# Rebalancing the prologue between the Vector and GpSimd queues: normalisation of the second token chunk, the head-variance chain and the first tile sum

A Trainium2 kernel in raw Bass, reviewed for correctness before it was run.

## The reference

~~~python
import numpy as np
import jax
import jax.numpy as jnp
def _softmax(x, axis=-1):
    return jax.nn.softmax(x, axis=axis)
def _gelu(x):
    return jax.nn.gelu(x, approximate=True)
def _silu(x):
    return jax.nn.silu(x)
def _sigmoid(x):
    return jax.nn.sigmoid(x)
def _layernorm(x, axis=-1, eps=1e-05):
    m = jnp.mean(x, axis=axis, keepdims=True)
    v = jnp.var(x, axis=axis, keepdims=True)
    return (x - m) / jnp.sqrt(v + eps)
def _scatter_add(tgt, idx, src, axis=0):
    return tgt.at[idx].add(src)
def _segment_sum(src, seg, n):
    return jax.ops.segment_sum(src, seg, n)
kernel_name = 'mk_cond_seq_d1_seqx_r2_a3c5b6'
def setup_inputs(seed: int=0):
    np.random.seed(seed)
    _w = jnp.asarray
    def _rec_inputs():
        import jax
        import jax.numpy as jnp
        _rk = jax.random.key(seed)
        x = -0.0003482 + 1 * jax.random.normal(jax.random.fold_in(_rk, 1), (2, 2048, 576), jnp.float32)
        _lenS = 2048 - jax.random.randint(jax.random.fold_in(_rk, 7), (2,), 0, max(1, 2048 // 4) + 1, jnp.int32)
        _lenS2 = 2048 - jax.random.randint(jax.random.fold_in(_rk, 8), (2,), 0, max(1, 2048 // 4) + 1, jnp.int32)
        cond_1152 = 0.00257642 + 1.0011 * jax.random.normal(jax.random.fold_in(_rk, 11), (2, 576), jnp.float32)
        return (x, cond_1152)
    x, cond_1152 = _rec_inputs()
    def _L0_cond_setup():
        import jax, jax.numpy as jnp
        import numpy as np
        H = 576
        NH = 16
        HD = H // NH
        MLP = int(H * 4.0)
        EPS = 1e-06
        def _ln(z, scale=None):
            m = jnp.mean(z, axis=-1, keepdims=True)
            v = jnp.mean(jnp.square(z - m), axis=-1, keepdims=True)
            y = (z - m) * jax.lax.rsqrt(v + EPS)
            if scale is not None:
                y = y * scale
            return y
        key = jax.random.key(seed)
        ks = jax.random.split(key, 16)
        B, N = (16, 512)
        x = jax.random.normal(ks[0], (B, N, H), dtype=jnp.float32)
        c = jax.random.normal(ks[1], (B, H), dtype=jnp.float32)
        def xav(k, fan_in, fan_out):
            lim = np.sqrt(6.0 / (fan_in + fan_out))
            return jax.random.uniform(k, (fan_in, fan_out), jnp.float32, -lim, lim)
        w_mod = 0.02 * jax.random.normal(ks[2], (H, 6 * H), dtype=jnp.float32)
        b_mod = 0.02 * jax.random.normal(ks[3], (6 * H,), dtype=jnp.float32)
        w_qkv = xav(ks[4], H, 3 * H)
        b_qkv = jnp.zeros((3 * H,), jnp.float32)
        g_q = jnp.ones((HD,), jnp.float32)
        g_k = jnp.ones((HD,), jnp.float32)
        w_proj = xav(ks[5], H, H)
        b_proj = jnp.zeros((H,), jnp.float32)
        w1 = xav(ks[6], H, MLP)
        b1 = jnp.zeros((MLP,), jnp.float32)
        w2 = xav(ks[7], MLP, H)
        b2 = jnp.zeros((H,), jnp.float32)
        return dict(x=x, c=c, w_mod=w_mod, b_mod=b_mod, w_qkv=w_qkv, b_qkv=b_qkv, g_q=g_q, g_k=g_k, w_proj=w_proj, b_proj=b_proj, w1=w1, b1=b1, w2=w2, b2=b2)
    _L0_cond_all = _L0_cond_setup()
    _L0_cond_in = {k: v for k, v in _L0_cond_all.items() if k in ('w_mod', 'b_mod', 'w_qkv', 'b_qkv', 'g_q', 'g_k', 'w_proj', 'b_proj', 'w1', 'b1', 'w2', 'b2')}
    del _L0_cond_all
    return {'x': x, 'cond_1152': cond_1152, 'L0_cond_w_mod': _L0_cond_in['w_mod'], 'L0_cond_b_mod': _L0_cond_in['b_mod'], 'L0_cond_w_qkv': _L0_cond_in['w_qkv'], 'L0_cond_b_qkv': _L0_cond_in['b_qkv'], 'L0_cond_g_q': _L0_cond_in['g_q'], 'L0_cond_g_k': _L0_cond_in['g_k'], 'L0_cond_w_proj': _L0_cond_in['w_proj'], 'L0_cond_b_proj': _L0_cond_in['b_proj'], 'L0_cond_w1': _L0_cond_in['w1'], 'L0_cond_b1': _L0_cond_in['b1'], 'L0_cond_w2': _L0_cond_in['w2'], 'L0_cond_b2': _L0_cond_in['b2']}
def reference(x, cond_1152, L0_cond_w_mod, L0_cond_b_mod, L0_cond_w_qkv, L0_cond_b_qkv, L0_cond_g_q, L0_cond_g_k, L0_cond_w_proj, L0_cond_b_proj, L0_cond_w1, L0_cond_b1, L0_cond_w2, L0_cond_b2):
    import jax
    import jax.numpy as jnp
    def _L0_cond_ref(x, c, w_mod, b_mod, w_qkv, b_qkv, g_q, g_k, w_proj, b_proj, w1, b1, w2, b2):
        import jax, jax.numpy as jnp
        import numpy as np
        H = 576
        NH = 16
        HD = H // NH
        MLP = int(H * 4.0)
        EPS = 1e-06
        def _ln(z, scale=None):
            m = jnp.mean(z, axis=-1, keepdims=True)
            v = jnp.mean(jnp.square(z - m), axis=-1, keepdims=True)
            y = (z - m) * jax.lax.rsqrt(v + EPS)
            if scale is not None:
                y = y * scale
            return y
        B, N, _ = x.shape
        mod = jax.nn.swish(c) @ w_mod + b_mod
        sh_msa, sc_msa, g_msa, sh_mlp, sc_mlp, g_mlp = jnp.split(mod, 6, axis=1)
        xn = _ln(x) * (1 + sc_msa[:, None, :]) + sh_msa[:, None, :]
        qkv = xn @ w_qkv + b_qkv
        qkv = qkv.reshape(B, N, 3, NH, HD).transpose(2, 0, 3, 1, 4)
        q, k, v = (qkv[0], qkv[1], qkv[2])
        q = _ln(q, g_q)
        k = _ln(k, g_k)
        attn = jax.nn.softmax(jnp.einsum('bhqd,bhkd->bhqk', q, k) * HD ** (-0.5), axis=-1)
        o = jnp.einsum('bhqk,bhkd->bhqd', attn, v)
        o = o.transpose(0, 2, 1, 3).reshape(B, N, H) @ w_proj + b_proj
        x = x + g_msa[:, None, :] * o
        xn2 = _ln(x) * (1 + sc_mlp[:, None, :]) + sh_mlp[:, None, :]
        h = jax.nn.gelu(xn2 @ w1 + b1, approximate=True)
        x = x + g_mlp[:, None, :] * (h @ w2 + b2)
        return x
    x = _L0_cond_ref(x, cond_1152, L0_cond_w_mod, L0_cond_b_mod, L0_cond_w_qkv, L0_cond_b_qkv, L0_cond_g_q, L0_cond_g_k, L0_cond_w_proj, L0_cond_b_proj, L0_cond_w1, L0_cond_b1, L0_cond_w2, L0_cond_b2)
    return x
_drawn_inputs = setup_inputs
def setup_inputs(seed=0):
    import zlib
    import numpy as np
    out = dict(_drawn_inputs(seed))
    spreads = {'L0_cond_b_qkv': (0.0, 0.33),
     'L0_cond_g_q': (1.0, 0.6),
     'L0_cond_g_k': (1.0, 0.6),
     'L0_cond_b_proj': (0.0, 0.289),
     'L0_cond_b1': (0.0, 0.361),
     'L0_cond_b2': (0.0, 0.329)}
    factors = {'L0_cond_b_mod': 4.309}
    for name, (base, spread) in spreads.items():
        noise = np.random.default_rng([zlib.crc32(name.encode()), seed]).standard_normal(out[name].shape)
        drawn = base * np.exp(spread * noise) if base else spread * noise
        out[name] = jnp.asarray(drawn.astype(out[name].dtype))
    for name, factor in factors.items():
        out[name] = (out[name] * factor).astype(out[name].dtype)
    return out
~~~

## The kernel before

This version passed the check below.

Parts that the change does not touch are left out, as marked.

~~~python
import concourse.bass as bass
import numpy as np
from concourse import mybir
from collections import namedtuple
from contextlib import ExitStack
F32 = mybir.dt.float32
F32R = mybir.dt.float32r
F16 = mybir.dt.float16
BF16 = mybir.dt.bfloat16
I32 = mybir.dt.int32
ALU = mybir.AluOpType
ACT = mybir.ActivationFunctionType
AX = mybir.AxisListType
B, N, H = 2, 2048, 576
NH = 16
HD = H // NH
MLP = 4 * H
EPS = 1e-6
P = 128
KF = H // P
KT = H - KF * P
KC = KF + 1
CH = 512
TPC = CH // P
NCH = N // CH
NT = N // P
GH = 4
NG = NH // GH
GW = GH * HD
QK = 2 * GH
VW = 2 * HD + 1
VP = VW + 1
RW = HD + 1
RP = RW + 1
SW = 3 * HD + 1
SP = 112
FT = MLP // P
HALF = H // 2
WS = 64.0
STEPS = NT // 2
UNITS = GH * NCH
LAG = 3
NP = 4
SAFE = 64.0
OT = 2
OS = 3 * 16
# ... lines 47 to 51 left out
class Start:
    AHEAD = 2
    SLICED = KC + 1
    COLS = 3 * GW
    def __init__(self, nc, ctx, keep, place, ps, wq, xhi, x, c, w_mod, b_mod, w_qkv, b_qkv, g_q, g_k, b2, gates_dram):
        sb = lambda n, s, d, at: place("st_" + n, s, d, at)
        sem = lambda n: ctx.enter_context(nc.semaphore("st_" + n))
# ... lines 59 to 206 left out
    def scale_gates(self, act, free):
        act.wait_ge(free, 3)
        act.wait_ge(self.rows_taken, 2)
        act.activation(self.gate_rows[:, 0, :], self.rows[1][:, 0:H], ACT.Copy, scale=1.0 / WS).then_inc(self.gates_ready, 1)
    def bias_gate(self, dve):
        dve.wait_ge(self.rows_taken, 2)
        dve.wait_ge(self.b2_loaded, 16)
        self.nc.vector.tensor_tensor(self.gate_rows[96:P, 1, :], self.rows[1][96:P, 0:H], self.b2_rows[96:P, :], ALU.mult).then_inc(self.gates_ready, 1)
    def centre(self, dve, g):
        nc, mean = self.nc, self.mean[g]
        whole = self.stage[g][:, :, 0:2 * GW].rearrange("p k (e d) -> p k e d", d=HD)
        dve.wait_ge(self.landed[g], 16 * 7)
        nc.vector.tensor_reduce(mean.rearrange("p (k e) -> p k e", e=8), whole, AX.X, ALU.add).then_inc(self.mean_ready, 1)
        dve.wait_ge(self.mean_ready, g + 1)
        nc.vector.scalar_tensor_tensor(out=whole, in0=bcast(mean.rearrange("p (k e) -> p k e", e=8), 3, HD), scalar=-1.0 / HD, in1=whole,
                                       op0=ALU.mult, op1=ALU.add).then_inc(self.centred, 1)
    def cut_high(self, act, g):
        st, cols = self.stage[g], self.group_cols(g)
        act.wait_ge(self.centred, g + 1)
        act.activation(self.wq[:, 0:KF, cols], st[:, 0:KF, :], ACT.Copy, scale=WS).then_inc(self.high, 1)
    def cut_high_tail(self, act, g):
        st, cols = self.stage[g], self.group_cols(g)
# ... lines 229 to 233 left out
        act.activation(self.wq[0:KT + 1, 9, cols], st[0:KT + 1, KC, :], ACT.Copy, scale=WS)
        act.activation(self.bias_hi[96:97], st[96:97, KC, :], ACT.Copy, scale=WS).then_inc(self.high, 1)
    def lower(self, out, src, hi):
        return self.nc.vector.scalar_tensor_tensor(out=out, in0=src, scalar=WS, in1=hi, op0=ALU.mult, op1=ALU.subtract)
# ... lines 238 to 248 left out
    def sum_word(self, dve, n, i):
        if n or i:
            dve.wait_ge(self.w_mean, n * self.SLICED + i)
        dve.wait_ge(self.w_loaded, 16 * 8 * (n + 1))
        self.nc.vector.tensor_reduce(self.lone[:, :], self.word[n][i][:, 0:2 * GW].rearrange("p (e d) -> p e d", d=HD), AX.X, ALU.add).then_inc(self.w_sum, 1)
    def centre_word(self, pool, n, i):
        m, heads = n * self.SLICED + i, self.word[n][i][:, 0:2 * GW].rearrange("p (e d) -> p e d", d=HD)
# ... lines 256 to 261 left out
    def high_word(self, act, n, i):
        cols, word, wq = self.group_cols(self.AHEAD + n), self.word[n][i], self.wq
        act.wait_ge(self.w_centred, n * self.SLICED + i + 1)
        if i < KF:
            last = act.activation(wq[:, i, cols], word, ACT.Copy, scale=WS)
        elif i == KF:
            act.activation(wq[0:KT, 8, cols], word[0:KT], ACT.Copy, scale=WS)
            last = act.activation(self.word_hi[n][KT:P], word[KT:P], ACT.Copy, scale=WS)
        else:
            act.wait_ge(self.w_low, n * self.SLICED + i)
            act.activation(wq[0:KT + 1, 9, cols], word[0:KT + 1], ACT.Copy, scale=WS)
            last = act.activation(self.word_hi[n][96:97], word[96:97], ACT.Copy, scale=WS)
        last.then_inc(self.w_high, 1)
    def low_word(self, dve, n, i):
# ... lines 276 to 283 left out
        last.then_inc(self.w_low, 1)
def split_products(xhi, xlo, w, tokens, cols, bias=True):
    for k in range(KF):
        yield xhi[:, k, tokens], w[:, k, cols]
        yield xhi[:, k, tokens], w[:, KF + k, cols]
        yield xlo[:, k, tokens], w[:, k, cols]
    yield xhi[:, KF, tokens], w[:, 8, cols]
    if bias:
        yield xlo[0:97, KF, tokens], w[0:97, 9, cols]
    else:
        yield xlo[:, KF, tokens], w[:, 8, cols]
def attention_mlp(nc, keep, place, x, c, w_mod, b_mod, w_qkv, b_qkv, g_q, g_k, b2, sums_dram, den_dram, rden_dram, mods_dram, out, halves,
                  w_proj, b_proj, w1, b1, w2, gates_dram):
    with ExitStack() as ctx:
        sem = lambda n: ctx.enter_context(nc.semaphore("at_" + n))
        xf = x.rearrange("b n h -> (b n) h")
        GROUPS = B * NG
        TILES = (GROUPS - 1) * NT
        STATS_IN, RSTD_IN, HATS_IN = NG - 4, NG - 3, NG - 2
        LATE_FROM = 9
        HOLE = 11 * P
        HAT_GROUPS, HAT_FIRST, HAT_TRIPLES, HAT_SPLIT = (HATS_IN, HATS_IN + 1), (0, 6, 10), (5, 3), 3
        PARTS = ((0, 0, 4, 2, 0), (1, 0, 4, 4, 1), (2, 0, 2, 5, 2), (2, 2, 4, 6, 3), (3, 0, 1, 7, 4), (3, 1, 2, 8, 4), (3, 2, 3, 9, 5), (3, 3, 4, 10, 5))
        RAWS, STORED = 10, (4, 4, 2, 2, 2, 2)
        sb = lambda n, s, d, at: place("at_" + n, s, d, at)
        wq = sb("wq", [P, 10, 3 * H], F16, 0)
        xhi = sb("xhi", [P, KC, N], F16, 34560)
        xlo = sb("xlo", [P, KC, N], F16, 55040)
        qk_even = sb("qk_even", [P, QK, N], F16, 75520)
        v32 = sb("v32", [P, 2 * NT, GH, HD], F32, 108288)
        qk_odd = sb("qk_odd", [P, QK, N], F16, 126720)
        stk = sb("stk", [P, 2, TPC, QK, P], F16, 126720)
        sq = sb("sq", [P, TPC, 2 * GW], F32, 143104)
        xc = sb("xc", [P, 2, TPC, QK, HD], F32, 147712)
        p = sb("p", [P, NP, 2 * CH], F32, 159488)
        plo = sb("plo", [P, NP, 2 * CH], F32R, 175872)
        xin = sb("xin", [P, 2 * TPC, H], F32, 159488)
        y = sb("y", [P, TPC, KC * P], F32, 177920)
        aff = sb("aff", [P, 2, CH], F32, 188160)
        v16 = sb("v16", [P, 2, NT, VP], F16, 192256)
        vr = sb("vr", [P, 2, NT, RP], F32R, 196992)
        oT = sb("oT", [VW, CH], F32, 201856)
        tstk = sb("tstk", [P, QK, P], F16, 203904)
        txc = sb("txc", [P, QK, HD], F32, 205952)
        xy = sb("xy", [P, KC * P], F32, 207104)
        nmv = sb("nmv", [P, NT, 2], F32, 209664)
        nrstd = sb("nrstd", [P, 2, NT], F32, 209792)
        tssq = sb("tssq", [P, 2, QK], F32, 209920)
        diag = sb("diag", [P, P], F16, 209984)
        nmax = sb("nmax", [P, 1], F32, 210240)
        mv = sb("mv", [P, TPC, 2], F32, 210272)
        rstd = sb("rstd", [P, 2, TPC], F32, 210304)
        ssq = sb("ssq", [P, 2, 2, TPC * QK], F32, 210336)
        stats = sb("stats", [P, TPC, 2, 6], F32, 210848)
        nstats = stats[:, 0, :, :]
        pgate = keep.gate[:, 16:20]
        qkT = (qk_even, qk_odd)
        ps = ctx.enter_context(nc.psum_tensor("at_ps", [P, 8, 512], F32))
# ... lines 342 to 347 left out
        x_loaded = [sem("x_loaded0"), sem("x_loaded1")]
        stats_ready, mv_ready, var_ready, rstd_ready, y_ready = sem("stats"), sem("mv"), sem("var"), sem("rstd"), sem("y")
        xt_ready, aff_ready, xhi_ready, xlo_ready = sem("xt"), sem("aff"), sem("xhi"), sem("xlo")
        qkv_ready, raw_ready = sem("qkv"), sem("raw")
        sq_ready, ssq_ready, msq_ready, hrstd_ready = sem("sq"), sem("ssq"), sem("msq"), sem("hrstd")
        yn_ready, yg_ready, high_ready, low_ready = sem("yn"), sem("yg"), sem("high"), sem("low")
        tq_stored = [sem(f"tq_stored{n}") for n in range(len(STORED))]
        scores_ready, exp_done, plo_ready, pv_done = sem("scores"), sem("exp"), sem("plo"), sem("pv")
        oT_ready, oT_stored = sem("oT"), sem("oT_stored")
        t_mm, t_sq, t_ssq, t_msq, t_rstd, t_yn, t_yg, t_high, t_low, t_stored = (
            sem("t_" + n) for n in ("mm", "sq", "ssq", "msq", "rstd", "yn", "yg", "high", "low", "stored"))
        n_loaded, n_stats, n_mv, n_var, n_rstd = (sem("n_" + n) for n in ("loaded", "stats", "mv", "var", "rstd"))
        n_rows, n_hole, n_scaled, n_hat, n_hi, n_lo, n_turned = (
            sem("n_" + n) for n in ("rows", "hole", "scaled", "hat", "hi", "lo", "turned"))
        w_loaded, w_high, w_low, w_stored = sem("w_loaded"), sem("w_high"), sem("w_low"), sem("w_stored")
        SLICED = NG
        SLICES = Mlp.SLICES
# ... lines 365 to 390 left out
        def _(sp):
            def load_x(t):
                if t >= 2:
                    sp.wait_ge(y_ready, t - 1)
                sp.dma_start(xin[:, (t % 2) * TPC:(t % 2 + 1) * TPC, :],
                             xf[t * CH:(t + 1) * CH, :].rearrange("(i p) n -> p i n", p=P)).then_inc(x_loaded[t % 2], 16)
# ... lines 397 to 423 left out
            for stored, tiles in zip(tq_stored, STORED):
                sp.wait_ge(stored, 16 * tiles)
            def store_sums(G, u):
                U = G * UNITS + u
# ... lines 428 to 441 left out
            def unit(G, u):
                U = G * UNITS + u
# ... lines 444 to 507 left out
        def _(pool):
            gate = lambda n: pool.tensor_tensor(pgate[:, n:n + 1], keep.eps[:, 0:1], keep.eps[:, 0:1], ALU.add)
            def head(Hh):
                part, h = (Hh // GH) % 2, Hh % GH
# ... lines 512 to 518 left out
                pool.tensor_tensor(v16[:, Hh % 2, :, RW:VW], v, v16[:, Hh % 2, :, 0:HD], ALU.subtract).then_inc(head_ready, 1)
            def head_of(n, t0, t1):
                v, tiles = v32[:, t0:t1, 0, :], slice(t0, t1)
                pool.wait_ge(raw_ready, RAWS if t1 == NT else 2 * t1 // TPC)
                gate(2)
                pool.tensor_copy(vr[:, 0, tiles, 0:HD], v)
                pool.tensor_copy(v16[:, 0, tiles, 0:HD], v).then_inc(first_head, 1)
                pool.wait_ge(first_head, 2 * n + 1)
                gate(1)
                pool.tensor_tensor(v16[:, 0, tiles, RW:VW], v, v16[:, 0, tiles, 0:HD], ALU.subtract).then_inc(first_head, 1)
            def tile_power(X):
                pool.wait_ge(t_msq, X + 1)
                pool.tensor_tensor(tssq[:, 1, :], tssq[:, 1, :], keep.power[:, 0:QK], ALU.pow).then_inc(t_rstd, 1)
            def rstd_of(t):
                pool.wait_ge(mv_ready, t + 1)
                pool.tensor_tensor(rstd[:, 0, :], mv[:, :, 1], keep.eps[:, 0:TPC], ALU.add).then_inc(var_ready, 1)
                pool.wait_ge(var_ready, t + 1)
                pool.tensor_tensor(rstd[:, 1, :], rstd[:, 0, :], keep.power[:, 0:TPC], ALU.pow).then_inc(rstd_ready, 1)
            def power(m):
                t, i0, i1 = PARTS[m][0:3]
                cols = slice(i0 * QK, i1 * QK)
                pool.wait_ge(ssq_ready, m + 1)
                pool.tensor_tensor(ssq[:, t % 2, 1, cols], ssq[:, t % 2, 0, cols], keep.head_eps[:, cols], ALU.add).then_inc(msq_ready, 1)
                pool.wait_ge(msq_ready, m + 1)
                pool.tensor_tensor(ssq[:, t % 2, 1, cols], ssq[:, t % 2, 1, cols], keep.power[:, cols], ALU.pow).then_inc(hrstd_ready, 1)
            pool.memset(keep.ident[:, :], 0.0).then_inc(start.ident_zero, 1)
            pool.memset(keep.ident16[:, :], 0.0).then_inc(start.ident_zero, 1)
            pool.memset(keep.power[:, :], -0.5)
            pool.memset(keep.eps[:, :], EPS)
            pool.memset(keep.head_eps[:, :], HD * EPS * WS * WS)
            pool.memset(keep.ones16[:, :], 1.0).then_inc(start.ident_zero, 1)
            pool.wait_ge(start.ident_zero, 3)
            for m in (keep.ident, keep.ident16):
                last = pool.affine_select(out=m[:, :], in_=m[:, :], compare_op=ALU.not_equal, fill=1.0,
                                          base=0, pattern=[[-1, P]], channel_multiplier=1)
            last.then_inc(start.ident_done, 1)
            rstd_of(0)
            for k in range(KC):
                pool.wait_ge(aff_ready, k + 1)
                pool.tensor_copy(xhi[:, k, 0:CH], aff[:, k % 2, :]).then_inc(xhi_ready, 1)
            rstd_of(1)
            rstd_of(2)
            power(0)
            pool.wait_ge(start.low, 2)
            pool.memset(v16[:, :, :, HD:HD + 1], 1.0)
            pool.memset(vr[:, :, :, HD:HD + 1].bitcast(F32), 1.0).then_inc(start.ones_ready, 1)
            rstd_of(3)
            pool.wait_ge(start.rows_ready, 2)
            for a in range(2):
                pool.memset(stk[:, a, :, 0:GH, 0:1], 0.0)
                pool.memset(stk[:, a, :, GH:QK, 0:1], 1.0)
                pool.memset(stk[:, a, :, :, SW:P], 0.0).then_inc(start.stk_ready, 1)
            power(1)
            head_of(0, 0, NT // 2)
            for m in range(2, len(PARTS)):
                power(m)
            tile_power(0)
            head_of(1, NT // 2, NT)
            for U in range(GROUPS * UNITS):
                G, u = U // UNITS, U % UNITS
                if U == RSTD_IN * UNITS:
                    pool.wait_ge(n_mv, NT + 1)
                    pool.tensor_tensor(nrstd[:, 0, :], nmv[:, :, 1], keep.eps[:, 0:1].broadcast_to([P, NT]), ALU.add).then_inc(n_var, 1)
                    pool.wait_ge(n_var, 1)
                    pool.tensor_tensor(nrstd[:, 1, :], nrstd[:, 0, :], keep.power[:, 0:NT], ALU.pow).then_inc(n_rstd, 1)
                if (G in HAT_GROUPS and u == 0) or (G == HATS_IN and u == LATE_FROM):
                    n = 2 if G > HATS_IN else int(u == LATE_FROM)
                    pool.wait_ge(n_rows, 16 * (1, 3, 4)[n])
                    if n < 2:
                        pool.memset(hat_lo[n][:, H:KC * P], 1.0)
                    pool.tensor_scalar(scale_row[n], scale_row[n], 1.0, None, ALU.add).then_inc(n_hole, 1)
                if U + 1 < TILES:
                    tile_power(U + 1)
# ... lines 592 to 599 left out
        def _(act):
# ... lines 601 to 604 left out
            def tile_high_again():
                act.copy(tstk[:, 0:GH, 1 + 2 * HD:SW], txc[:, 0:GH, :])
                act.copy(tstk[:, GH:QK, 1 + HD:1 + 2 * HD], txc[:, GH:QK, :]).then_inc(t_high, 1)
            def tile_v(X, row):
                act.wait_ge(t_mm, X + 1)
                act.activation(v32[:, bass.ds(row, 1), :, :].rearrange("p a h d -> p (a h d)"), tile_bank(X, 2 * GW, 3 * GW),
                               ACT.Copy, scale=1.0 / WS)
            def tile_square(X):
                act.wait_ge(t_low, X + 1)
# ... lines 614 to 624 left out
            def word_high(i):
                act.wait_ge(w_loaded, 16 * i + 16)
                act.wait_ge(w_stored, 32 * i + 32)
                act.activation(word_hi, word, ACT.Copy, scale=WS).then_inc(w_high, 1)
            def unit(G, u, sliced=False):
                U = G * UNITS + u
                at_end = isinstance(u, int) and u == UNITS - 1
                first = isinstance(u, int) and U == 0
                X = U + 1
# ... lines 634 to 678 left out
            def raw(n):
# ... lines 680 to 685 left out
                act.activation(v32[:, t * TPC + i0:t * TPC + i1, :, :].rearrange("p i h d -> p i (h d)"),
                               ps[:, i0:i1, 2 * GW:3 * GW], ACT.Copy, scale=1.0 / WS).then_inc(raw_ready, 1)
            def square(m):
                t, i0, i1, raws, _ = PARTS[m]
                act.wait_ge(raw_ready, raws)
                if m:
                    act.wait_ge(ssq_ready, m)
                act.activation(sq[:, i0:i1, :], xc[:, t % 2, i0:i1, :, :].rearrange("p i e d -> p i (e d)"), ACT.Square).then_inc(sq_ready, 1)
            def high(m):
                t, i0, i1 = PARTS[m][0:3]
# ... lines 696 to 702 left out
                act.copy(part[:, :, 0:GH, 1 + 2 * HD:SW], heads[:, :, 0:GH, :])
                act.copy(part[:, :, GH:QK, 1 + HD:1 + 2 * HD], heads[:, :, GH:QK, :]).then_inc(high_ready, 1)
            act.dma_start(start.gain2[:, 0, :], bcast(g_q, 0, P)).then_inc(start.small_loaded, 16)
            act.dma_start(start.gain2[:, 1, :], bcast(g_k, 0, P)).then_inc(start.small_loaded, 16)
# ... lines 707 to 790 left out
        def _(dve):
            def tile_sum(X):
                dve.wait_ge(t_sq, X + 1)
                nc.vector.tensor_reduce(tssq[:, 0, :], txc[:, :, :], AX.X, ALU.add).then_inc(t_ssq, 1)
                dve.wait_ge(t_ssq, X + 1)
                nc.vector.tensor_scalar_add(tssq[:, 1, :], tssq[:, 0, :], HD * EPS * WS * WS).then_inc(t_msq, 1)
            def tile_normal(X):
                dve.wait_ge(t_rstd, X + 1)
# ... lines 799 to 807 left out
            def word_lower(i):
                dve.wait_ge(w_high, i + 1)
                nc.vector.scalar_tensor_tensor(out=word_lo, in0=word, scalar=WS, in1=word_hi, op0=ALU.mult, op1=ALU.subtract).then_inc(w_low, 1)
            def stats_row(G, u, s):
                half = UNITS // 2
# ... lines 813 to 824 left out
            def hat_shifted(n, r):
                dve.wait_ge(n_scaled, r + 1)
                nc.vector.scalar_tensor_tensor(out=halved(xy[:, 0:H]), in0=halved(xy[:, 0:H]), scalar=nrstd[:, 1, r:r + 1], in1=shift_row[n],
                                               op0=ALU.mult, op1=ALU.add).then_inc(n_hat, 1)
            def hat_lower(n, r):
                dve.wait_ge(n_hi, r + 1)
                nc.vector.tensor_tensor(hat_lo[n][:, 0:H], xy[:, 0:H], hat_hi[n][:, 0:H], ALU.subtract).then_inc(n_lo, 1)
            def unit(G, u, sliced=False):
                U = G * UNITS + u
                at_end = isinstance(u, int) and u == UNITS - 1
                first = isinstance(u, int) and U == 0
                X = U + 1
                tail, fresh = G < GROUPS - 1, G < GROUPS - 2 or (G == GROUPS - 2 and not at_end)
                for s in range(STEPS):
# ... lines 839 to 850 left out
                    if fresh and s == 4:
                        tile_sum(X)
                    r = stats_row(G, u, s)
                    if r is not None and s % 4 == 0:
# ... lines 855 to 884 left out
            nc.vector.memset(tstk[:, 0:GH, 0:1], 0.0)
            nc.vector.memset(tstk[:, GH:QK, 0:1], 1.0)
            nc.vector.memset(tstk[:, :, SW:P], 0.0)
            for n, (s_, credit) in enumerate(((exp_done, 2), (pv_done, 1), (oT_ready, OT), (oT_stored, OS * OT), (g_max, 1),
                                               (t_stored, 16), (t_high, 1), (t_yn, 1), (t_low, 1), (n_mv, 1), (n_lo, 1), (n_turned, 32))):
                nc.vector.memset(keep.gate[:, n:n + 1], 0.0).then_inc(s_, credit)
            nc.vector.memset(keep.gate[:, 22:23], 0.0).then_inc(w_stored, 32)
            rest.credits()
            def stats_of(t):
                dve.wait_ge(x_loaded[t % 2], 16 * (t // 2 + 1))
                if t:
                    dve.wait_ge(mv_ready, t)
                    dve.wait_ge(y_ready, t)
                nc.vector.memset(keep.gate[:, 23:24], 0.0)
                for i in range(TPC):
                    for h in range(2):
                        last = nc.vector.bn_stats(stats[:, i, h, :], xin[:, (t % 2) * TPC + i, h * HALF:(h + 1) * HALF])
                last.then_inc(stats_ready, 1)
                dve.wait_ge(stats_ready, t + 1)
                nc.vector.memset(keep.gate[:, 20:21], 0.0)
                for i in range(TPC):
                    last = nc.vector.bn_aggr(mv[:, i, :], stats[:, i, :, :].rearrange("p a b -> p (a b)"))
                last.then_inc(mv_ready, 1)
            def normalise(t):
                dve.wait_ge(rstd_ready, t + 1)
                if t:
                    dve.wait_ge(xt_ready, t * KC)
                for i in range(TPC):
                    for c0, c1, at in ((0, H, 0), (KF * P, H, H)):
                        last = nc.vector.tensor_scalar(y[:, i, at:at + c1 - c0], xin[:, (t % 2) * TPC + i, c0:c1], mv[:, i, 0:1],
                                                       rstd[:, 1, i:i + 1], ALU.subtract, ALU.mult)
                last.then_inc(y_ready, 1)
            def low_x(t, k):
                n, rows = t * KC + k, P if k < KF else KT
                dve.wait_ge(xhi_ready, n + 1)
                nc.vector.tensor_tensor(xlo[0:rows, k, t * CH:(t + 1) * CH], aff[0:rows, n % 2, :],
                                        xhi[0:rows, k, t * CH:(t + 1) * CH], ALU.subtract).then_inc(xlo_ready, 1)
            def sum_of(m):
                t, i0, i1 = PARTS[m][0:3]
                dve.wait_ge(sq_ready, m + 1)
                nc.vector.tensor_reduce(ssq[:, t % 2, 0, i0 * QK:i1 * QK], sq[:, i0:i1, :].rearrange("p i (e d) -> p i e d", e=QK), AX.X, ALU.add).then_inc(ssq_ready, 1)
            def normal(m):
                t, i0, i1 = PARTS[m][0:3]
                dve.wait_ge(hrstd_ready, m + 1)
                heads = xc[:, t % 2, i0:i1, :, :].rearrange("p i e d -> p (i e) d")
                nc.vector.scalar_tensor_tensor(out=heads, in0=heads, scalar=HD ** 0.5, in1=bcast(ssq[:, t % 2, 1, i0 * QK:i1 * QK], 2, HD),
                                               op0=ALU.mult, op1=ALU.mult).then_inc(yn_ready, 1)
                dve.wait_ge(yn_ready, m + 1)
                queries = xc[:, t % 2, i0:i1, 0:GH, :]
                nc.vector.tensor_tensor(queries, queries, bcast(bcast(keep.gain[:, :], 1, GH), 1, i1 - i0), ALU.mult).then_inc(yg_ready, 1)
            def low(m):
                t, i0, i1 = PARTS[m][0:3]
                part = stk[:, t % 2, i0:i1, :, :]
                dve.wait_ge(high_ready, 2 * m + 1)
                for e, at in ((0, 1 + HD), (GH, 1 + 2 * HD)):
                    last = nc.vector.tensor_tensor(part[:, :, e:e + GH, at:at + HD], xc[:, t % 2, i0:i1, e:e + GH, :],
                                                   part[:, :, e:e + GH, 1:1 + HD], ALU.subtract)
                last.then_inc(low_ready, 1)
            start.silu(dve)
            stats_of(0)
            start.centre(dve, 0)
            normalise(0)
            start.cut_low(dve, 0)
            start.cut_low_tail(dve, 0)
            stats_of(1)
            for k in range(KC):
                low_x(0, k)
            normalise(1)
            start.centre(dve, 1)
            start.gains(dve)
            low_x(1, 0)
            low_x(1, 1)
            stats_of(2)
            low_x(1, 2)
            low_x(1, 3)
            low_x(1, 4)
            normalise(2)
            sum_of(0)
            stats_of(3)
            low_x(2, 0)
            low_x(2, 1)
            start.cut_low(dve, 1)
            start.cut_low_tail(dve, 1)
            low_x(2, 2)
            low_x(2, 3)
            low_x(2, 4)
            normalise(3)
            normal(0)
            sum_of(1)
            low(0)
            start.bias_gate(dve)
            low_x(3, 0)
            low_x(3, 1)
            low_x(3, 2)
            low_x(3, 3)
            sum_of(2)
            low_x(3, 4)
            normal(1)
            sum_of(3)
            normal(2)
            low(1)
            sum_of(4)
            normal(3)
            sum_of(5)
            low(2)
            normal(4)
            sum_of(6)
            low(3)
            normal(5)
            sum_of(7)
            low(4)
            normal(6)
            low(5)
            tile_sum(0)
            dve.wait_ge(start.gain_step, 4)
            dve_unsafe = dve.value_load(keep.unsafe[0:1, 0:1], min_val=0, max_val=1)
            normal(7)
            low(6)
            low(7)
            for G in range(GROUPS):
                with dve.If(dve_unsafe > 0):
                    with dve.Fori(0, GH * NT) as n:
                        g, h, i = G * GH * NT + n, n // NT, n % NT
                        dve.wait_ge(g_scores, g + 1)
                        nc.vector.tensor_reduce(nmax[:, 0:1], ps[:, 0:NCH, :].rearrange("p a n -> p (a n)"), AX.X, ALU.max,
                                                negate=True).then_inc(g_max, 1)
                        dve.wait_ge(g_max, g + 2)
                        nc.vector.tensor_scalar(diag[:, :], keep.ident16[:, :], nmax[:, 0:1], None, ALU.mult).then_inc(g_diag, 1)
                        dve.wait_ge(g_row, g + 1)
                        nc.vector.tensor_copy(qkT[G % 2][0:1, bass.ds(h, 1), bass.ds(i * P, P)].rearrange("p a n -> p (a n)"),
                                              row_bank(G)[0:1, 0:P]).then_inc(g_done, 1)
                    dve.nop()
                sliced = min(max(SLICES - (G - SLICED) * UNITS, 0), UNITS) if G >= SLICED else 0
                if G <= HAT_GROUPS[1] or G == GROUPS - 1:
                    for u in range(UNITS - 1):
                        unit(G, u)
                elif sliced in (0, UNITS):
                    with dve.Fori(0, UNITS - 1) as u:
                        unit(G, u, sliced > 0)
                else:
# ... lines 1025 to 1031 left out
        def _(pe):
# ... lines 1033 to 1067 left out
            def turn(t, ks):
                for k in ks:
                    n = t * KC + k
                    if k == 0:
                        pe.wait_ge(y_ready, t + 1)
                    if n >= 2:
                        pe.wait_ge(aff_ready, n - 1)
# ... lines 1075 to 1139 left out
            def attend(G, h, qc):
                u = h * NCH + qc
                U = G * UNITS + u
# ... lines 1143 to 1169 left out
            for G in range(GROUPS):
                with pe.If(pe_unsafe > 0):
                    with pe.Fori(0, GH * NT) as n:
                        g, h, i = G * GH * NT + n, n // NT, n % NT
                        if G == 0:
                            pe.wait_ge(raw_ready, RAWS)
                            for stored, tiles in zip(tq_stored, STORED):
                                pe.wait_ge(stored, 16 * tiles)
                        else:
                            pe.wait_ge(t_stored, 16 * G * NT + 16)
# ... lines 1180 to 1213 left out
class Mlp:
    UNITS_DONE = B * NG * UNITS
    TILES = (B * NG - 1) * NT
    CHUNKS = B * NCH
    DW = NH * N // P
    SLICES = KC + 1 + KC * (MLP // H) + FT
    DEN_IN, INVERT_IN = 12, 14
    ADD_IN, LOW_IN = ({u: k for k, u in enumerate(at)} for at in ((1, 3, 4, 5, 7), (2, 4, 5, 6, 8)))
    SUMS_AT = {2: 2, 4: 3, 5: 4}
    MULTIPLY_IN = HIGH_IN = ADD_IN
    PROJECT_IN = {9 + i: i for i in range(TPC)}
    PROJECT_AT = (None, None, (0, 3), (3, 6), (6, 8), (8, 10), (10, 12), (12, 14))
    NORMAL_IN = {10 + i: i for i in range(TPC)}
    TURN_IN = 14
    TURN_AT, AFFINE_AT, LOW_X_AT = ({s: k for k, s in enumerate(at)} for at in ((0, 1, 3, 4, 6), (1, 2, 4, 5, 7), (2, 3, 5, 6)))
    ADD_AT, HIGH_AT, LOW_AT = ({f + at: k for k, f in enumerate((1, 4, 8, 11, 14))} for at in (0, 1, 2))
    LATE = 4
    WITH_DOWN = ((0, 1), (2, 3), (4,), ())
    def __init__(self, nc, ctx, keep, place, ps, ends, x, sums_dram, den_dram, rden_dram, out, halves, b1, gates_dram):
        sb = lambda n, s, d, at: place("ml_" + n, s, d, at)
        sem = lambda n: ctx.enter_context(nc.semaphore("ml_" + n))
# ... lines 1235 to 1383 left out
    def gpsimd_early(self, pool, u):
        if u in self.ADD_IN:
            k = self.ADD_IN[u]
            pool.wait_ge(self.ends.pv_done, (self.UNITS_DONE - UNITS + u) * STEPS + 2)
            pool.wait_ge(self.held_loaded[k % 2], 16 * self.so_far[k])
            pool.tensor_tensor(self.total(k), self.total(k), self.slot[:, k % 2, 1, :], ALU.add).then_inc(self.added, 1)
        if u == self.TURN_IN:
            for k in range(KC):
                self.first_high(pool, k)
        if u in self.NORMAL_IN:
            i = self.NORMAL_IN[u]
            pool.wait_ge(self.first_mv, i + 1)
            pool.tensor_tensor(self.rstd[:, 0, i:i + 1], self.mv[:, i, 1:2], self.keep.eps[:, 0:1], ALU.add).then_inc(self.first_var, 1)
            pool.wait_ge(self.first_var, i + 1)
            pool.tensor_tensor(self.rstd[:, 1, i:i + 1], self.rstd[:, 0, i:i + 1], self.keep.power[:, 0:1], ALU.pow).then_inc(self.first_rstd, 1)
    def gpsimd(self, pool):
        pool.wait_ge(self.gates_loaded, 16)
        for J in range(self.CHUNKS):
            if J:
                pool.wait_ge(self.mv_ready, J)
                pool.tensor_tensor(self.rstd[:, 0, :], self.mv[:, :, 1], self.keep.eps[:, 0:TPC], ALU.add).then_inc(self.var_ready, 1)
                pool.wait_ge(self.var_ready, J)
                pool.tensor_tensor(self.rstd[:, 1, :], self.rstd[:, 0, :], self.keep.power[:, 0:TPC], ALU.pow).then_inc(self.rstd_ready, 1)
            if J == 0:
                pool.wait_ge(self.ends.pv_done, self.UNITS_DONE * STEPS + 1)
            pool.wait_ge(self.y_ready, J + 1)
            for i in range(TPC):
                row = self.x1[:, (J % 2) * TPC + i, :]
# ... lines 1412 to 1433 left out
    def scalar(self, act):
        def gelu(J, f):
# ... lines 1436 to 1438 left out
            act.activation(self.g32[:, f % 2, :], self.up_bank(f), ACT.Gelu_apprx_tanh, bias=self.b1col[:, f:f + 1],
                           scale=1.0 / WS).then_inc(self.gelu_done, 1)
        act.wait_ge(self.b1_loaded, 16)
        for J in range(self.CHUNKS):
# ... lines 1443 to 1450 left out
    def add_o(self, dve, J, k):
        dve.wait_ge(self.held_loaded[k % 2], 16 * (self.per_chunk[k % 2] * J + self.so_far[k]))
        self.nc.vector.tensor_tensor(self.total(k), self.total(k), self.slot[:, k % 2, 1, :], ALU.add).then_inc(self.added, 1)
    def multiply_o(self, dve, J, k):
        dve.wait_ge(self.added, J * KC + k + 1)
# ... lines 1456 to 1463 left out
    def vector_early(self, dve, u, s):
# ... lines 1465 to 1478 left out
        if u in self.NORMAL_IN:
# ... lines 1480 to 1490 left out
            if s == 5:
# ... lines 1492 to 1496 left out
                if i == TPC - 1:
                    last.then_inc(self.y_ready, 1)
        if u == self.TURN_IN and s in self.LOW_X_AT:
            self.low_x(dve, 0, self.LOW_X_AT[s])
# ... lines 1501 to 1506 left out
    def add_part(self, dve, J, i, r, after):
        row = self.x1[:, (J % 2) * TPC + i, :]
        dve.wait_ge(self.pair_taken, r + 1)
        self.nc.vector.tensor_tensor(row, row, self.part[:, i % 2, :], ALU.add).then_inc(after, 1)
    def low_x(self, dve, J, k):
        dve.wait_ge(self.xhi_ready, J * KC + k + 1)
        self.nc.vector.tensor_tensor(self.xlo[:, k, :], self.aff[:, k % 2, :], self.xhi[:, k, :], ALU.subtract).then_inc(self.xlo_ready, 1)
    def vector(self, dve):
# ... lines 1515 to 1518 left out
        def last_residual(J, i, r):
            for half in range(2):
# ... lines 1521 to 1524 left out
                dve.wait_ge(self.pair_taken, r + half + 1)
                nc.vector.tensor_tensor(row, row, part, ALU.add).then_inc(self.out_ready, 1)
        def project(J, r0):
            dve.wait_ge(self.x_loaded, 16 * (J + 1))
# ... lines 1529 to 1543 left out
            for i in range(TPC):
                for c0, c1, at in ((0, H, 0), (KF * P, H, H)):
                    last = nc.vector.tensor_scalar(self.tok[:, i, at:at + c1 - c0], row(i)[:, c0:c1], self.mv[:, i, 0:1],
                                                   self.rstd[:, 1, i:i + 1], ALU.subtract, ALU.mult)
            last.then_inc(self.y_ready, 1)
        def hidden(J, f):
            m = J * FT + f
# ... lines 1551 to 1580 left out
    def turn_y(self, pe, J, ks):
        pe.wait_ge(self.y_ready, J + 1)
        for k in ks:
            if k >= 2 or J:
# ... lines 1585 to 1688 left out
class Keep:
    def __init__(self, ctx, nc):
        sb = lambda n, s, d: ctx.enter_context(nc.sbuf_tensor(n, s, d))
# ... lines 1692 to 1701 left out
def dit_block(nc, x, c, w_mod, b_mod, w_qkv, b_qkv, g_q, g_k, w_proj, b_proj, w1, b1, w2, b2, out, o_dram, gates_dram):
    sums_dram = nc.dram_tensor("head_sums", (2, B * NCH, H, CH), F32, kind="Internal").ap()
    den_dram = nc.dram_tensor("head_den", (B * NCH, NH, CH), F32, kind="Internal").ap()
    rden_dram = nc.dram_tensor("head_rden", (B * NCH, NH, CH), F32, kind="Internal").ap()
    mods_dram = nc.dram_tensor("mod_rows", (2, H), F32, kind="Internal").ap()
    halves = Halves(nc.dram_tensor("w_proj_halves", (2, H + 1, H), F16, kind="Internal").ap(),
                    nc.dram_tensor("w1_halves", (2, H, MLP), F16, kind="Internal").ap(),
                    nc.dram_tensor("w2_halves", (2, MLP, H), F16, kind="Internal").ap())
    with ExitStack() as ctx:
        keep = Keep(ctx, nc)
        def place(name, shape, dtype, at):
            with ExitStack() as one:
                if at:
                    one.enter_context(nc.sbuf_tensor(name + "_below", [P, at // 4], F32))
                return one.enter_context(nc.sbuf_tensor(name, shape, dtype))
        attention_mlp(nc, keep, place, x, c, w_mod, b_mod, w_qkv, b_qkv, g_q, g_k, b2, sums_dram, den_dram, rden_dram, mods_dram, out, halves,
                      w_proj, b_proj, w1, b1, w2, gates_dram)
_INS = ["x", "cond_1152"] + ["L0_cond_" + n for n in
        ("w_mod", "b_mod", "w_qkv", "b_qkv", "g_q", "g_k", "w_proj", "b_proj", "w1", "b1", "w2", "b2")]
def kernel(**inputs):
# ... lines 1722 to 1726 left out
    for name in _INS:
        a = _np.ascontiguousarray(inputs[name])
        arrays[f"in_{name}"] = a
        args.append(nc.dram_tensor(f"in_{name}", a.shape, mybir.dt.from_np(a.dtype), kind="ExternalInput").ap())
    out = nc.dram_tensor("out_0", (B, N, H), F32, kind="ExternalOutput").ap()
    o_dram = nc.dram_tensor("attention_out", (B, N, H), F32, kind="Internal").ap()
    gates_dram = nc.dram_tensor("gates_row", (B * 3 * H,), F32, kind="Internal").ap()
# ... lines 1734 to 1736 left out
~~~

## The change

The change shortens the prologue by interleaving the second chunk's normalisation with the first chunk's low-half subtractions, so that the Vector queue does not sit waiting on `xhi_ready`. GpSimd computes the second chunk's reciprocal deviation after two of its five `xhi` copies, so `normalise(1, ...)` can start early. For the last four single-tile parts, Vector adds the head epsilon itself straight after its reduction, which removes one GpSimd instruction from each part's chain. `tile_sum(0)` moves behind `normal(7)` and `low(6)` so that it no longer delays the final parts.

~~~diff
--- before.py
+++ after.py
@@ -301,8 +301,9 @@
         TILES = (GROUPS - 1) * NT
         STATS_IN, RSTD_IN, HATS_IN = NG - 4, NG - 3, NG - 2
         LATE_FROM = 9
         HOLE = 11 * P
+        SINGLES_FROM = 4
         HAT_GROUPS, HAT_FIRST, HAT_TRIPLES, HAT_SPLIT = (HATS_IN, HATS_IN + 1), (0, 6, 10), (5, 3), 3
         PARTS = ((0, 0, 4, 2, 0), (1, 0, 4, 4, 1), (2, 0, 2, 5, 2), (2, 2, 4, 6, 3), (3, 0, 1, 7, 4), (3, 1, 2, 8, 4), (3, 2, 3, 9, 5), (3, 3, 4, 10, 5))
         RAWS, STORED = 10, (4, 4, 2, 2, 2, 2)
         sb = lambda n, s, d, at: place("at_" + n, s, d, at)
@@ -536,10 +537,11 @@
                 pool.tensor_tensor(rstd[:, 1, :], rstd[:, 0, :], keep.power[:, 0:TPC], ALU.pow).then_inc(rstd_ready, 1)
             def power(m):
                 t, i0, i1 = PARTS[m][0:3]
                 cols = slice(i0 * QK, i1 * QK)
-                pool.wait_ge(ssq_ready, m + 1)
-                pool.tensor_tensor(ssq[:, t % 2, 1, cols], ssq[:, t % 2, 0, cols], keep.head_eps[:, cols], ALU.add).then_inc(msq_ready, 1)
+                if m < SINGLES_FROM:
+                    pool.wait_ge(ssq_ready, m + 1)
+                    pool.tensor_tensor(ssq[:, t % 2, 1, cols], ssq[:, t % 2, 0, cols], keep.head_eps[:, cols], ALU.add).then_inc(msq_ready, 1)
                 pool.wait_ge(msq_ready, m + 1)
                 pool.tensor_tensor(ssq[:, t % 2, 1, cols], ssq[:, t % 2, 1, cols], keep.power[:, cols], ALU.pow).then_inc(hrstd_ready, 1)
             pool.memset(keep.ident[:, :], 0.0).then_inc(start.ident_zero, 1)
             pool.memset(keep.ident16[:, :], 0.0).then_inc(start.ident_zero, 1)
@@ -555,9 +557,10 @@
             rstd_of(0)
             for k in range(KC):
                 pool.wait_ge(aff_ready, k + 1)
                 pool.tensor_copy(xhi[:, k, 0:CH], aff[:, k % 2, :]).then_inc(xhi_ready, 1)
-            rstd_of(1)
+                if k == 1:
+                    rstd_of(1)
             rstd_of(2)
             power(0)
             pool.wait_ge(start.low, 2)
             pool.memset(v16[:, :, :, HD:HD + 1], 1.0)
@@ -904,17 +907,18 @@
                 nc.vector.memset(keep.gate[:, 20:21], 0.0)
                 for i in range(TPC):
                     last = nc.vector.bn_aggr(mv[:, i, :], stats[:, i, :, :].rearrange("p a b -> p (a b)"))
                 last.then_inc(mv_ready, 1)
-            def normalise(t):
+            def normalise(t, tiles=range(TPC)):
                 dve.wait_ge(rstd_ready, t + 1)
                 if t:
                     dve.wait_ge(xt_ready, t * KC)
-                for i in range(TPC):
+                for i in tiles:
                     for c0, c1, at in ((0, H, 0), (KF * P, H, H)):
                         last = nc.vector.tensor_scalar(y[:, i, at:at + c1 - c0], xin[:, (t % 2) * TPC + i, c0:c1], mv[:, i, 0:1],
                                                        rstd[:, 1, i:i + 1], ALU.subtract, ALU.mult)
-                last.then_inc(y_ready, 1)
+                if TPC - 1 in tiles:
+                    last.then_inc(y_ready, 1)
             def low_x(t, k):
                 n, rows = t * KC + k, P if k < KF else KT
                 dve.wait_ge(xhi_ready, n + 1)
                 nc.vector.tensor_tensor(xlo[0:rows, k, t * CH:(t + 1) * CH], aff[0:rows, n % 2, :],
@@ -922,8 +926,11 @@
             def sum_of(m):
                 t, i0, i1 = PARTS[m][0:3]
                 dve.wait_ge(sq_ready, m + 1)
                 nc.vector.tensor_reduce(ssq[:, t % 2, 0, i0 * QK:i1 * QK], sq[:, i0:i1, :].rearrange("p i (e d) -> p i e d", e=QK), AX.X, ALU.add).then_inc(ssq_ready, 1)
+                if m >= SINGLES_FROM:
+                    dve.wait_ge(ssq_ready, m + 1)
+                    nc.vector.tensor_scalar_add(ssq[:, t % 2, 1, i0 * QK:i1 * QK], ssq[:, t % 2, 0, i0 * QK:i1 * QK], HD * EPS * WS * WS).then_inc(msq_ready, 1)
             def normal(m):
                 t, i0, i1 = PARTS[m][0:3]
                 dve.wait_ge(hrstd_ready, m + 1)
                 heads = xc[:, t % 2, i0:i1, :, :].rearrange("p i e d -> p (i e) d")
@@ -946,11 +953,16 @@
             normalise(0)
             start.cut_low(dve, 0)
             start.cut_low_tail(dve, 0)
             stats_of(1)
-            for k in range(KC):
-                low_x(0, k)
-            normalise(1)
+            low_x(0, 0)
+            low_x(0, 1)
+            normalise(1, (0, 1))
+            low_x(0, 2)
+            normalise(1, (2,))
+            low_x(0, 3)
+            low_x(0, 4)
+            normalise(1, (3,))
             start.centre(dve, 1)
             start.gains(dve)
             low_x(1, 0)
             low_x(1, 1)
@@ -994,13 +1006,13 @@
             sum_of(7)
             low(4)
             normal(6)
             low(5)
-            tile_sum(0)
             dve.wait_ge(start.gain_step, 4)
             dve_unsafe = dve.value_load(keep.unsafe[0:1, 0:1], min_val=0, max_val=1)
             normal(7)
             low(6)
+            tile_sum(0)
             low(7)
             for G in range(GROUPS):
                 with dve.If(dve_unsafe > 0):
                     with dve.Fori(0, GH * NT) as n:
~~~

## The check

The check is the build for the chip, then a run in the instruction-level simulator with its race detector on. The run must end, and the outputs must be finite and agree with the reference within bounds. The ways it can end:

A. it passes
B. a data race: two accesses to the same memory (SBUF, PSUM or DRAM) that nothing orders, a PSUM bank conflict among them
C. a semaphore race: a wait that different increments can meet, or an increment or clear that is not ordered with a wait and can change what the wait sees
D. deadlock or hang: instructions wait on each other for ever, whether the build finds the cycle, the simulator stops, or the run times out
E. NaN or inf turns up in an output or on the way
F. wrong values: finite, but they differ from the reference by more than the check allows
G. a read of memory that was never written or still holds another tile's data, or an access out of bounds
H. the build refuses the kernel: no space, an operand or instruction that the hardware rules do not allow, or a check of the builder such as low-precision accumulation
I. the chip stops the program with an error

## The review, before the run

**`msq_ready` (least trusted).** Before the change, GpSimd alone raised this semaphore. Now `power(m)` raises it on GpSimd for m = 0..3, and `sum_of(m)` raises it on Vector for m = 4..7. GpSimd still waits `pool.wait_ge(msq_ready, m + 1)` for every m.

For m = 3 the wait is for 4. The intended fourth increment is GpSimd's own add in `power(3)`. Vector's first increment comes from `sum_of(4)`, so the question is what puts that one after `power(3)`'s add.

- The Vector queue runs `sum_of(3)`, `normal(2)`, `low(1)`, `sum_of(4)`. The latest GpSimd event it has waited for is `hrstd_ready` ≥ 3 in `normal(2)`, which is the end of `power(2)`.
- `normal(3)`, the first consumer of `power(3)`, comes after `sum_of(4)`.
- `sum_of(4)` also waits for `sq_ready` ≥ 5. `square(4)` needs `raw_ready` ≥ 7 and `ssq_ready` ≥ 4, and neither comes from `power(3)`.
- ScalarE cannot supply the link through `high(3)`, which consumes `normal(3)`'s output.

With the count at 3, either GpSimd's add or Vector's `tensor_scalar_add` can make it 4. If Vector's comes first, the wait passes before the add into `ssq[:, 0, 1, 16:32]` has completed. The following `pow` reads that same range.

By timing GpSimd should win. Its add covers 16 columns, while Vector has `normal(2)`, `low(1)` and a reduction still to run. Simulated values are therefore probably right, but nothing in the code orders the two increments.

The other thresholds are sound. Waits for 1..3 precede `hrstd_ready` = 3, which `sum_of(4)` follows. Waits for 5..8 come after all four GpSimd increments.

Other semaphores with two producers in this kernel are ordered. The handover of `xhi_ready` from GpSimd's five copies passes through `low_x(0, 4)` and then `y_ready`, and the new order keeps `normalise(1, (3,))` after `low_x(0, 4)`.

**`ssq` data.** `sum_of(4..7)` writes slot 1, last used by part 1. Vector's `normal(1)` waited for `hrstd_ready` and then for its own `yn_ready`, so those readers are done. The new add waits for `ssq_ready` ≥ m + 1, so it reads a completed reduction. The constant `HD * EPS * WS * WS` equals the one stored in `head_eps`.

**`normalise(1, ...)` and `y`.** It waits for `xt_ready` ≥ 5, so all of chunk 0's transposes have finished reading `y`. Turn 4 needs `aff_ready` ≥ 3. Two `aff` slots mean `aff` 2 needs only `low_x(0, 0)`, which now precedes `normalise(1, (0, 1))`. The visible waits give no cycle. `y_ready` rises only after tile 3, so `load_x(3)`, `stats_of(2)` and `turn(1)` see the same meaning as before.

**`rstd_of(1)` moved.** It waits for `mv_ready` ≥ 2. `stats_of(1)` precedes every `low_x(0, k)` on Vector and waits for `y_ready` ≥ 1, so `normalise(0)` has finished with `mv` and `rstd`. GpSimd has already issued copies 0 and 1, which cover `low_x(0, 0)` and `low_x(0, 1)`. Copy 2 is not needed until after `normalise(1, (0, 1))`. No deadlock.

**`tile_sum(0)` moved.** GpSimd's `tile_power(0)` follows `power(7)`, so `normal(7)` can proceed first. `low(6)` needs `high(6)`, which depends on `normal(6)`. Nothing visible before `tile_sum(0)` waits for its result.

**Shapes, space and numerics.** The new instruction repeats a form already used in `tile_sum`. There are no new allocations, and PSUM use does not change. The partial `normalise` calls cover tiles 0, 1, 2 and 3 once each.

The two-producer count is a real protocol fault under a detector that checks semaphore order, even though the simulated timing hides it.

Chances: A 22%, B 6%, C 63%, D 4%, E 1%, F 2%, G 1%, H 1%, I 0%.

Forecast: C

## The result

The version failed with a semaphore race.

~~~text
SemaphoreRace: DVE (I-6875) increments semaphore 115:at_msq from 4 to 5 and is not ordered after Pool (I-1868)'s wait for it >= 4, which can be met by Pool (I-1866) (incremented it to 4) and also by this update: on hardware the wait may pass after either.
~~~

## The repair

A later version passed the same check. Against the failing version:

~~~diff
--- before.py
+++ after.py
@@ -297,18 +297,19 @@
     with ExitStack() as ctx:
         sem = lambda n: ctx.enter_context(nc.semaphore("at_" + n))
         xf = x.rearrange("b n h -> (b n) h")
         GROUPS = B * NG
         TILES = (GROUPS - 1) * NT
         STATS_IN, RSTD_IN, HATS_IN = NG - 4, NG - 3, NG - 2
         LATE_FROM = 9
         HOLE = 11 * P
         SINGLES_FROM = 4
+        single_msq = sem('single_msq')
         HAT_GROUPS, HAT_FIRST, HAT_TRIPLES, HAT_SPLIT = (HATS_IN, HATS_IN + 1), (0, 6, 10), (5, 3), 3
         PARTS = ((0, 0, 4, 2, 0), (1, 0, 4, 4, 1), (2, 0, 2, 5, 2), (2, 2, 4, 6, 3), (3, 0, 1, 7, 4), (3, 1, 2, 8, 4), (3, 2, 3, 9, 5), (3, 3, 4, 10, 5))
         RAWS, STORED = 10, (4, 4, 2, 2, 2, 2)
         sb = lambda n, s, d, at: place("at_" + n, s, d, at)
         wq = sb("wq", [P, 10, 3 * H], F16, 0)
         xhi = sb("xhi", [P, KC, N], F16, 34560)
         xlo = sb("xlo", [P, KC, N], F16, 55040)
         qk_even = sb("qk_even", [P, QK, N], F16, 75520)
         v32 = sb("v32", [P, 2 * NT, GH, HD], F32, 108288)
@@ -535,19 +536,21 @@
                 pool.tensor_tensor(rstd[:, 0, :], mv[:, :, 1], keep.eps[:, 0:TPC], ALU.add).then_inc(var_ready, 1)
                 pool.wait_ge(var_ready, t + 1)
                 pool.tensor_tensor(rstd[:, 1, :], rstd[:, 0, :], keep.power[:, 0:TPC], ALU.pow).then_inc(rstd_ready, 1)
             def power(m):
                 t, i0, i1 = PARTS[m][0:3]
                 cols = slice(i0 * QK, i1 * QK)
                 if m < SINGLES_FROM:
                     pool.wait_ge(ssq_ready, m + 1)
                     pool.tensor_tensor(ssq[:, t % 2, 1, cols], ssq[:, t % 2, 0, cols], keep.head_eps[:, cols], ALU.add).then_inc(msq_ready, 1)
-                pool.wait_ge(msq_ready, m + 1)
+                    pool.wait_ge(msq_ready, m + 1)
+                else:
+                    pool.wait_ge(single_msq, m - SINGLES_FROM + 1)
                 pool.tensor_tensor(ssq[:, t % 2, 1, cols], ssq[:, t % 2, 1, cols], keep.power[:, cols], ALU.pow).then_inc(hrstd_ready, 1)
             pool.memset(keep.ident[:, :], 0.0).then_inc(start.ident_zero, 1)
             pool.memset(keep.ident16[:, :], 0.0).then_inc(start.ident_zero, 1)
             pool.memset(keep.power[:, :], -0.5)
             pool.memset(keep.eps[:, :], EPS)
             pool.memset(keep.head_eps[:, :], HD * EPS * WS * WS)
             pool.memset(keep.ones16[:, :], 1.0).then_inc(start.ident_zero, 1)
             pool.wait_ge(start.ident_zero, 3)
             for m in (keep.ident, keep.ident16):
@@ -923,19 +926,19 @@
                 dve.wait_ge(xhi_ready, n + 1)
                 nc.vector.tensor_tensor(xlo[0:rows, k, t * CH:(t + 1) * CH], aff[0:rows, n % 2, :],
                                         xhi[0:rows, k, t * CH:(t + 1) * CH], ALU.subtract).then_inc(xlo_ready, 1)
             def sum_of(m):
                 t, i0, i1 = PARTS[m][0:3]
                 dve.wait_ge(sq_ready, m + 1)
                 nc.vector.tensor_reduce(ssq[:, t % 2, 0, i0 * QK:i1 * QK], sq[:, i0:i1, :].rearrange("p i (e d) -> p i e d", e=QK), AX.X, ALU.add).then_inc(ssq_ready, 1)
                 if m >= SINGLES_FROM:
                     dve.wait_ge(ssq_ready, m + 1)
-                    nc.vector.tensor_scalar_add(ssq[:, t % 2, 1, i0 * QK:i1 * QK], ssq[:, t % 2, 0, i0 * QK:i1 * QK], HD * EPS * WS * WS).then_inc(msq_ready, 1)
+                    nc.vector.tensor_scalar_add(ssq[:, t % 2, 1, i0 * QK:i1 * QK], ssq[:, t % 2, 0, i0 * QK:i1 * QK], HD * EPS * WS * WS).then_inc(single_msq, 1)
             def normal(m):
                 t, i0, i1 = PARTS[m][0:3]
                 dve.wait_ge(hrstd_ready, m + 1)
                 heads = xc[:, t % 2, i0:i1, :, :].rearrange("p i e d -> p (i e) d")
                 nc.vector.scalar_tensor_tensor(out=heads, in0=heads, scalar=HD ** 0.5, in1=bcast(ssq[:, t % 2, 1, i0 * QK:i1 * QK], 2, HD),
                                                op0=ALU.mult, op1=ALU.mult).then_inc(yn_ready, 1)
                 dve.wait_ge(yn_ready, m + 1)
                 queries = xc[:, t % 2, i0:i1, 0:GH, :]
                 nc.vector.tensor_tensor(queries, queries, bcast(bcast(keep.gain[:, :], 1, GH), 1, i1 - i0), ALU.mult).then_inc(yg_ready, 1)
~~~

## Which parts matter

Each of these was run through the same check:

- only the part of the repair at lines 306 to 306 (from `HAT_GROUPS, HAT_FIRST, HAT_TRIPLES, HAT_SPLIT = (HATS_IN, HATS_IN + 1)`) of the failing version: failed with a semaphore race, as before
- the repair without its part at lines 544 to 544 (from `pool.wait_ge(msq_ready, m + 1)`) of the failing version: deadlocked ("DeadlockException: Deadlock detected! / simulate(): machine quiescent with 38 timeline(s) still parked — deadlock: /   core 0 I-11764: parked on DeviceAcquire { device: Engine { engine: PE, component: WAIT_STAGE }, role: OTHER, parts: DeviceParts { mask: 65535, mode: 0 } }")
- the repair without its part at lines 932 to 932 (from `nc.vector.tensor_scalar_add(ssq[:, t % 2, 1, i0 * QK:i1 * QK], ssq[:, `) of the failing version: failed with a semaphore race, as before

## Why

**The fault.** `msq_ready` gained a second producer. `power(m)` on GpSimd still raises it for m = 0..3, under `if m < SINGLES_FROM:`. For m = 4..7 the new `tensor_scalar_add` in `sum_of(m)` on Vector raises it. GpSimd waits `pool.wait_ge(msq_ready, m + 1)` for every m.

A threshold names one producer only if increments from elsewhere cannot arrive in its place. GpSimd's four adds bring the count to 1, 2, 3 and 4. The wait in `power(3)` is for 4 and is meant to see GpSimd's own fourth add. Vector's first increment, in `sum_of(4)`, is meant to be the fifth.

Nothing in the visible code makes it the fifth:

- The Vector queue reads `sum_of(3)`, `normal(2)`, `low(1)`, `sum_of(4)`, `normal(3)`. The last result of `power` that Vector has consumed before `sum_of(4)` is `hrstd_ready` ≥ 3, in `normal(2)`. That is the end of `power(2)`.
- `normal(3)`, which waits for the result of `power(3)`, stands after `sum_of(4)`.
- `sum_of(4)` also waits for `sq_ready` ≥ 5. `square(4)` waits for `raw_ready` ≥ 7 and `ssq_ready` ≥ 4. `ssq_ready` is raised by Vector itself.

From a count of 3, either engine may therefore supply the 4. The message says the same. I-1866 is the GpSimd add that made the count 4, I-1868 is the wait for 4, and I-6875 is Vector's update from 4 to 5, which is not ordered after that wait. In the simulated run GpSimd came first. The detector objects to the missing order, not to a value it saw.

**The repair.** It gives the Vector increments their own semaphore, `single_msq`. Three parts work together:

- The declaration. Alone, it left the same race.
- `.then_inc(single_msq, 1)` in `sum_of`. Without it, the run failed with a semaphore race as before, since Vector still raised `msq_ready`.
- The split wait in `power`: `msq_ready` for m < 4, otherwise `pool.wait_ge(single_msq, m - SINGLES_FROM + 1)`. Without it, the run deadlocked. `msq_ready` then stops at 4 after `power(3)`, while `power(4)` waits for 5, which no instruction supplies. In code order Vector then reaches `normal(4)` and waits for `hrstd_ready` ≥ 5, which that `power(4)` would have raised. The message printed names only one parked PE instruction, so this chain comes from the code.

This is a cure and does not merely silence the check. Each semaphore now counts the increments of one engine, from 1 to 4, and each threshold names one instruction.

In the repaired order `sum_of(5)` still precedes `normal(4)`, so its increment need not follow the wait of `power(4)`. That version passed. A later increment from the same queue was accepted there, while one from another engine had been refused.

**Not involved.** The earlier `rstd_of(1)`, the split `normalise(1, ...)`, the moved `tile_sum(0)` and the Vector add itself all remain in the passing version.

**Not settled.** The lines of `raw` that are left out could have added an order, but the message shows that they did not. Moving `normal(3)` ahead of `sum_of(4)` should also order the two increments (not run), at the cost of some overlap.

## On a chip

The tool message says that on hardware the wait may pass after either increment, so the `pow` of `power(3)` could start before the add into `ssq[:, 0, 1, 16:32]` has completed. By the code this needs Vector to get through `normal(2)`, `low(1)` and the whole of `sum_of(4)` between the end of `power(2)` and the completion of that one add, which looks unlikely. No run on a chip is shown, and since both instructions cover the same partitions, so that each Q7 core would read only what it wrote itself, nothing shown says whether stale values would be read.

## The review in hindsight

The review named the fault and chose the right letter. The deciding step was to ask, for the one threshold at the handover, what puts Vector's first increment after GpSimd's fourth: "The latest GpSimd event it has waited for is `hrstd_ready` ≥ 3 in `normal(2)`, which is the end of `power(2)`." It then placed `normal(3)` after `sum_of(4)` and ruled out `square(4)` by its waits. The tool's message matches in threshold, in both engines and in the order in which the run happened.

It also separated the harmless thresholds, 1..3 and 5..8, from the bad one, and cleared the moved `rstd_of(1)`, the split `normalise` and the moved `tile_sum(0)`. The repaired version keeps all three and passes.

One step was thin. "Other semaphores with two producers in this kernel are ordered" rests on the single example of `xhi_ready`.

## What to carry to other kernels

When a step moves from one engine to another for only some trips, check its semaphore at the trip where the producer changes. Check that the new engine's first increment is ordered after every wait that the old engine's increments are meant to meet, or after those increments themselves, and does not merely come later in simulated time. If no wait supplies that order, give the new producer its own semaphore and move both the increments and the matching waits to it. Moving the increments alone deadlocked here, and moving the waits alone left the race.
